# A change to a kernel

A Trainium2 kernel in raw Bass. Each change is traced through the code before it is run; then its result is given, and at the end why.

## The inputs

From the reference program:

~~~python
kernel_name = 'mk_decoder_preln_d1_seqx_r8_5bf762'
~~~

The reference program's inputs, by name, type and shape:

~~~text
x: float32 [32, 128, 128]
ctx_1024: float32 [32, 128, 128]
fside_Bx16xSxS2_0: float32 [32, 16, 128, 128]
fside_SxS2_0: float32 [128, 128]
mask_BxS2_bf0: bool [32, 128]
L0_attn_Wq: float32 [128, 128]
L0_attn_Wk: float32 [128, 128]
L0_attn_Wv: float32 [128, 128]
L0_attn_Wf: float32 [128, 256]
L0_attn_g_norm_w: float32 [32]
L0_attn_Wo: float32 [128, 128]
L0_xattn_Wq: float32 [128, 128]
L0_xattn_bq: float32 [128]
L0_xattn_Wk: float32 [128, 128]
L0_xattn_bk: float32 [128]
L0_xattn_Wv: float32 [128, 128]
L0_xattn_bv: float32 [128]
L0_xattn_Wo: float32 [128, 128]
L0_xattn_bo: float32 [128]
L0_ffn_wi: float32 [512, 128]
L0_ffn_bi: float32 [512]
L0_ffn_wo: float32 [128, 512]
L0_ffn_bo: float32 [128]
L0_ffn_lora_A: float32 [8, 16, 128]
L0_ffn_lora_B: float32 [8, 512, 16]
L0_ffn_gate_w: float32 [8, 128]
L0_ffn_gate_b: float32 [8]
~~~

## The kernel

This version passes the check below. Parts that the changes do not touch are left out, as marked.

~~~python
import concourse.bass as bass
from concourse import mybir
from contextlib import ExitStack
B, T, D = 32, 128, 128
GH, GK, GM = 4, 32, 64
XH, XD = 16, 8
XG = 4
NI = XH // XG
F, E, R = 512, 8, 16
FC = F // 128
PAIRS = B // 2
GROUP = 4
# ... lines 13 to 16 left out
def need(engine, semaphore, count):
    if isinstance(count, int) and count <= 0:
        return
    engine.wait_ge(semaphore, count)
# ... lines 21 to 29 left out
def decoder(nc, x, ctx_in, fside, amask, kmask, g_wq, g_wk, g_wv, g_wf, g_norm, g_wo,
# ... lines 31 to 35 left out
    with stack:
        def sb(name, shape, dt=fp32):
            return stack.enter_context(nc.sbuf_tensor(name, shape, dt))
        def sem(name):
            return stack.enter_context(nc.semaphore(name))
        X = sb("X", [128, B, D])
        ident = sb("ident", [128, 128])
# ... lines 43 to 45 left out
        stats = sb("stats", [128, GROUP, 6])
        meanvar = sb("meanvar", [128, GROUP, 2])
        vareps = sb("vareps", [128, GROUP])
        rstd = sb("rstd", [128, GROUP])
# ... lines 50 to 70 left out
        x_bias = sb("x_bias", [128, 128])
        in_head = sb("in_head", [128, XH])
        k_mask = sb("k_mask", [128, XG])
        half_mask = sb("half_mask", [128, 128])
        amask_sb = sb("amask_sb", [128, 128])
        kmask_sb = sb("kmask_sb", [128, B * 128], u8)
# ... lines 77 to 84 stand in the diff
        twos = sb("twos", [1, 128])
        f_bias = sb("f_bias", [128, 128])
        gb_sb = sb("gb_sb", [128, E])
        before = sb("before", [128, E, E])
        P = sb("c_P", [128, 2, XH, 128])
        spare = P[:].rearrange("p q (n c) t -> p (q n) c t", c=FC)
        x_w_raw, wi_raw, lb_raw, wo_raw, bi_wide, lb_in = (spare[:, k, :, :] for k in range(6))
        HIGH, LOW = 0, 1
        PASSES = ((HIGH, HIGH), (HIGH, LOW), (LOW, HIGH))
        NT = GROUP * 128
        xs = sb("xs", [128, 2, 2, NT], fp32r)
        um = sb("um", [128, 2, 2, 2, NT], fp32r)
# ... lines 97 to 101 left out
        def carve(shape):
            n = 1
            for k in shape[1:]:
                n *= k
            part = shared[:, at[0]:at[0] + n]
            at[0] += n
            assert at[0] <= SHARED
            names = "abcde"[:len(shape) - 1]
            if len(names) == 1:
                return part
            return part.rearrange(f"p ({' '.join(names)}) -> p {' '.join(names)}", **dict(zip(names, shape[1:])))
        banks = stack.enter_context(nc.psum_tensor("banks", [128, 8, 512], fp32))
# ... lines 114 to 127 left out
        s_wcopy = sem("transposed_weights_copied")
# ... lines 129 to 132 left out
        def bank(i):
            return banks[:, i, :]
# ... lines 135 to 137 left out
        def setup_sync(sp):
# ... lines 139 to 144 left out
            sp.dma_start(lb_in.rearrange("p c k -> p (c k)").rearrange("p (e n) -> p e n", e=E),
                         lora_b.rearrange("e (p c) r -> p e (c r)", c=FC)).then_inc(s_fw, 16)
            sp.dma_start(wo_raw, wo.rearrange("d (c f) -> d c f", c=FC)).then_inc(s_fw, 16)
            sp.dma_start(la_raw[:], lora_a.rearrange("e r d -> (e r) d")).then_inc(s_fw, 16)
            sp.dma_start(gw_raw[:], gate_w).then_inc(s_fw, 16)
            for c in range(FC):
                sp.dma_start(bi_col[:, c:c + 1], bi[c * 128:(c + 1) * 128, None]).then_inc(s_small, 16)
            sp.dma_start(fbo_row[:], bo[None, :]).then_inc(s_small, 16)
            sp.dma_start(gb_sb[:], gate_b[None, :].broadcast_to([128, E])).then_inc(s_small, 16)
# ... lines 154 to 159 left out
            sp.dma_start(kmask_sb[:], kmask.rearrange("b s -> (b s)")[None, :].broadcast_to([128, B * 128])).then_inc(s_km, 16)
# ... lines 161 to 167 left out
        GW, GO, XW, FW, SMALL = 16 * 4, 16 * 5, 16 * 9, 16 * 5, 16 * (FC + 2)
# ... lines 169 to 182 left out
        def setup_identity(pool):
            fill(pool, (minus_half, -0.5), (minus_one, -1.0), (slot_eps, GK * EPS), (eps_tile, EPS), (ident, 0.0))
            keep(pool, ident, ALU.not_equal, 0, [[-1, 128]], 1, other=1.0)
            pool.sem_inc(s_ident, 1)
        def setup_slot_masks(pool):
# ... lines 188 to 190 left out
            pool_step(pool, nc.gpsimd.tensor_scalar(tri_centred[0:T // 2, :], tri_centred[0:T // 2, :], -1.0 / GATE_DIV, None,
                                                    ALU.add))
# ... lines 193 to 201 left out
        def setup_lora(pool):
            pool.wait_ge(s_fw, FW)
            nc.gpsimd.tensor_copy(lb_raw.rearrange("p c (e r) -> p c e r", r=R),
                                  lb_in.rearrange("p c k -> p (c k)").rearrange("p (e c r) -> p c e r", e=E, c=FC)).then_inc(s_lb, 1)
        def setup_constants(pool):
            fill(pool, (ones, 1.0), (twos, 2.0), (vp, 0.0), (head_ones, 0.0), (in_head, 1.0), (before, 1.0))
            keep(pool, before, ALU.is_gt, 0, [[1, E], [-1, E]], 0)
# ... lines 209 to 215 left out
        def setup_tensor_0(pe):
            pe.wait_ge(s_xw, XW)
            turn_weights((bank(6)[:, 128 * i:128 * i + 128], x_w_raw[:, i, :], ident[:]) for i in range(4))
        def setup_tensor_1(pe):
            pe.wait_ge(s_fw, FW)
            turn_weights((bank(7)[:, 128 * c:128 * c + 128], wi_raw[:, c, :], ident[:]) for c in range(FC))
            turn_weights(((bank(3)[:, 0:128], la_raw[:], ident[:]), (bank(3)[:, 128:128 + E], gw_raw[:], ident[0:E, 0:E])))
            turn_weights((bank(5)[:, 128 * c:128 * c + 128], wo_raw[:, c, :], ident[:]) for c in range(FC))
            pe.wait_ge(s_lb, 1)
            places = bank(4).rearrange("k (p c) -> k c p", c=FC)
            turn_weights((places[:, c, :], lb_raw[:, c, :], ident[:]) for c in range(FC))
        def setup_tensor_2(pe):
            pe.wait_ge(s_const, 1)
            pe.wait_ge(s_wcopy, 4)
# ... lines 230 to 233 left out
            for c in range(FC):
                nc.tensor.matmul(bank(6)[:, 128:256], bi_wide[:, c, :], woT[:, c, :], start=(c == 0), stop=False)
            nc.tensor.matmul(bank(6)[:, 128:256], twos[:], fbo_row[:], start=False, stop=True).then_inc(s_wT, 1)
        def setup_vector_0(dve):
            dve.wait_ge(s_xw, XW)
            nc.vector.tensor_scalar(half_mask[:], amask_sb[:], 0.5, None, ALU.mult)
            nc.vector.tensor_scalar(bq_col[:], bq_raw[:], 0.5 * float(XD) ** -0.5, None, ALU.mult)
            nc.vector.tensor_copy(bv_wide[:], bv_col[:].broadcast_to([128, 128])).then_inc(s_dconst, 1)
            dve.wait_ge(s_small, SMALL)
            nc.vector.tensor_scalar(neg_bi[:], bi_col[:], -1.0, None, ALU.mult)
            nc.vector.tensor_copy(bi_wide, bi_col[:, :, None].broadcast_to([128, FC, 128])).then_inc(s_dconst, 1)
            dve.wait_ge(s_wT, 1)
            nc.vector.tensor_copy(x_wT[:].rearrange("p i d -> p (i d)"), bank(6)).then_inc(s_wcopy, 1)
# ... lines 247 to 254 stand in the diff
            dve.wait_ge(s_wT, 5)
            nc.vector.tensor_copy(lb_s[:, HIGH, :], bank(4)).then_inc(s_wcopy, 1)
            dve.wait_ge(s_wcopy, 2)
            nc.vector.tensor_tensor(wi_s[:, LOW, :], bank(7), wi_s[:, HIGH, :], ALU.subtract).then_inc(s_dconst, 1)
            dve.wait_ge(s_wcopy, 5)
            nc.vector.tensor_tensor(lb_s[:, LOW, :], bank(4), lb_s[:, HIGH, :], ALU.subtract).then_inc(s_dconst, 1)
            dve.wait_ge(s_const, 1)
            dve.wait_ge(s_go, GO)
            nc.vector.tensor_reduce(k_mask[:], in_head[:].rearrange("p (i j) -> p j i", j=XG), AX.X, ALU.add)
            nc.vector.tensor_scalar(g_wo_sb[:], g_wo_raw[:], g_norm_col[:], float(GK) ** 0.5, ALU.mult,
                                    ALU.mult).then_inc(s_dconst, 1)
        def setup_vector_2(dve):
            dve.wait_ge(s_wT, 6)
            nc.vector.tensor_copy(x_bias[:], bank(6)[:, 0:128])
            nc.vector.tensor_copy(f_bias[:], bank(6)[:, 128:256]).then_inc(s_wcopy, 1)
        xn = carve([128, 2, 128])
        xT = carve([128, 2, 2, 128])
# ... lines 272 to 278 left out
        lg = carve([128, 2 * GH, GM])
        mx = carve([128, 2 * GH])
# ... lines 281 to 295 left out
        G = {n: sem("g_" + n) for n in (
            "stats", "aggr", "vareps", "rstd", "lower", "neg", "xn", "xTp", "xT", "z", "abs", "exp1", "ln", "ls", "sig", "dec",
            "silu", "qbd", "csum", "eminus", "s", "sTp", "sT", "a", "am", "l", "vp", "v",
            "lgts", "mx", "shift", "p", "sum", "ri", "pe", "pp", "ppTp", "ppT", "b", "bm", "o", "un", "sq", "ss", "rt", "r",
            "onT", "y", "x1")}
        def bc(ap, n):
            return ap[:, None, :].broadcast_to([128, n, ap.shape[1]])
        def inner(ap, n):
            return ap[:, :, None].broadcast_to([128, ap.shape[1], n])
        def gsa_tensor(pe, t, par, gate, turn, intra, mix, finish, ahead, only=None):
            def x_turned():
                need(pe, G["xn"], t + 1)
                need(pe, G["sT"], t - 1)
                need(pe, G["rt"], t - 3)
                for b in range(2):
                    last = nc.tensor.transpose(bank(2)[:, 128 * b:128 * b + 128], xn[:, b, :], ident[:])
                last.then_inc(G["xTp"], 1)
            def queries_keys_gates():
                need(pe, G["xT"], t + 1)
                need(pe, G["silu"], t)
                both = xT[:, par, :, :].rearrange("p b t -> p (b t)")
                for w in range(2):
                    nc.tensor.matmul(bank(0)[:, 256 * w:256 * w + 256], g_wqkf[:, 128 * w:128 * w + 128], both, start=True, stop=True)
                for b in range(2):
                    last = nc.tensor.matmul(bank(1)[:, 256 * b:256 * b + 256], xT[:, par, b, :], g_wqkf[:, 256:512],
# ... lines 321 to 328 left out
            def values():
                p, q = t - 1, 1 - par
                need(pe, G["s"], p + 1)
                for b in range(2):
                    last = nc.tensor.matmul(bank(3)[:, 128 * b:128 * b + 128], xT[:, q, b, :], g_wv_sb[:], start=True, stop=True)
                last.then_inc(G["vp"], 1)
            def s_turned():
                p, q = t - 1, 1 - par
                need(pe, G["s"], p + 1)
                need(pe, G["xT"], upto(t + 1, PAIRS))
                need(pe, G["rt"], t - 3)
                for b in range(2):
                    for c in range(2):
                        i = 2 * b + c
                        last = nc.tensor.transpose(bank(2)[:, 128 * i:128 * i + 128], sp_[:, q, b, 128 * c:128 * c + 128], ident[:])
# ... lines 344 to 362 left out
            def weights_turned():
# ... lines 364 to 366 left out
                for b in range(2):
                    for c in range(2):
                        i = 2 * b + c
                        last = nc.tensor.transpose(bank(7)[:, 128 * i:128 * i + 128], pp[:, b, 128 * c:128 * c + 128], ident[:])
# ... lines 371 to 383 left out
            def outputs():
# ... lines 385 to 427 left out
        def gsa_normalise(act, p):
# ... lines 429 to 434 left out
            last.then_inc(G["xn"], 1)
        def gsa_scalar(act, t, par, gate, turn, intra, mix, finish, ahead, only=None):
            def x_turned():
                need(act, G["xTp"], t + 1)
                need(act, G["vp"], t - 1)
                nc.scalar.copy(xT[:, par, :, :], bank(2)[:, 0:256].rearrange("p (b t) -> p b t", b=2)).then_inc(G["xT"], 1)
            def absolutes():
                need(act, G["z"], t + 1)
                need(act, G["ls"], t)
                nc.scalar.activation(wk[:], banks[:, 0:2, :], ACT.Abs).then_inc(G["abs"], 1)
# ... lines 445 to 468 left out
            def s_turned():
# ... lines 470 to 472 left out
                nc.scalar.copy(spT[:, q, :, :, :].rearrange("p b c t -> p (b c t)"), bank(2)).then_inc(G["sT"], 1)
            def slot_exps():
                need(act, G["shift"], t - 1)
                nc.scalar.activation(lg[:], lg[:], ACT.Exp).then_inc(G["p"], 1)
            def weights_turned():
# ... lines 478 to 480 left out
                nc.scalar.copy(ppT[:, q, :, :, :].rearrange("p b c t -> p (b c t)"), bank(7)).then_inc(G["ppT"], 1)
            def outputs():
# ... lines 483 to 485 left out
                nc.scalar.copy(un[:, q, :], bank(6)[:, 0:256]).then_inc(G["un"], 1)
# ... lines 487 to 525 left out
        def gsa_stats(dve, p):
            need(dve, G["aggr"], 2 * p)
            for b in range(2):
                nc.vector.bn_stats(stats[:, b, :], X[:, 2 * p + b, :]).then_inc(G["stats"], 1)
            need(dve, G["neg"], p)
            hold(dve, G["stats"], 2 * p + 2, s_passed)
            for b in range(2):
                nc.vector.bn_aggr(meanvar[:, b, :], stats[:, b, :]).then_inc(G["aggr"], 1)
        def gsa_vector(dve, t, par, gate, turn, intra, mix, finish, ahead, only=None):
            def log_sigmoid():
# ... lines 536 to 539 left out
                nc.vector.scalar_tensor_tensor(LS[:].rearrange("p b n -> p (b n)"),
                                               banks[:, 0:2, :].rearrange("p b n -> p (b n)"), 0.0,
                                               wk[:].rearrange("p b n -> p (b n)"), ALU.min, ALU.subtract).then_inc(G["ls"], 1)
            def silu():
# ... lines 544 to 546 left out
                nc.vector.tensor_tensor(qkT[:, q, :, :, :].rearrange("p w b t -> p (w b t)"), bank(0), sg[:],
                                        ALU.mult).then_inc(G["silu"], 1)
            def slots():
# ... lines 550 to 553 left out
                nc.vector.scalar_tensor_tensor(sp_[:, q, :, :].rearrange("p b m -> p (b m)"),
                                               dec[:].rearrange("p b m -> p (b m)"), 1.0, bank(3),
                                               ALU.subtract, ALU.mult).then_inc(G["s"], 1)
            def causal_attention():
# ... lines 558 to 560 left out
                nc.vector.tensor_tensor(Am[:], banks[:, 4:6, :].rearrange("p a (h t) -> p (a h) t", t=128),
                                        bc(mask_a[:], 2 * GH), ALU.mult).then_inc(G["am"], 1)
            def slot_logits():
# ... lines 564 to 566 left out
                nc.vector.tensor_tensor(lgp, lgp, Ep[:, q, :, :].rearrange("p b (h m) -> p (b h) m", m=GM), ALU.mult).then_inc(G["lgts"], 1)
            def slot_maxima():
# ... lines 569 to 571 left out
                nc.vector.tensor_reduce(mx[:], lgp, AX.X, ALU.max).then_inc(G["mx"], 1)
                need(dve, G["mx"], p + 1)
                need(dve, G["pp"], p)
                nc.vector.tensor_tensor(lg[:], lgp, inner(mx[:], GM), ALU.subtract).then_inc(G["shift"], 1)
            def slot_sums():
# ... lines 577 to 579 left out
                nc.vector.tensor_reduce(rs[:], lg[:], AX.X, ALU.add).then_inc(G["sum"], 1)
# ... lines 581 to 585 left out
            def causal_mix():
# ... lines 587 to 589 left out
                nc.vector.tensor_tensor(Bm[:], banks[:, 6:8, :].rearrange("p a (h t) -> p (a h) t", t=128),
                                        bc(mask_b[:], 2 * GH), ALU.mult).then_inc(G["bm"], 1)
            def values():
# ... lines 593 to 596 left out
            def add_to_stream():
# ... lines 598 to 600 left out
                nc.vector.tensor_tensor(x1, bank(3)[:, 0:256].rearrange("p (b d) -> p b d", b=2), x1, ALU.add).then_inc(G["x1"], 1)
# ... lines 602 to 628 left out
        def gsa_rstd(pool, p):
# ... lines 630 to 632 left out
            nc.gpsimd.tensor_tensor(lower[:, 0:2], meanvar[:, 0:2, 0], minus_one[:, 0:2], ALU.mult).then_inc(G["lower"], 1)
            nc.gpsimd.tensor_tensor(vareps[:, 0:2], meanvar[:, 0:2, 1], eps_tile[:, 0:2], ALU.add).then_inc(G["vareps"], 1)
# ... lines 635 to 637 left out
            nc.gpsimd.tensor_tensor(rstd[:, 0:2], vareps[:, 0:2], minus_half[:, 0:2], ALU.pow).then_inc(G["rstd"], 1)
            need(pool, G["rstd"], p + 1)
            nc.gpsimd.tensor_tensor(neg_mean[:, 0:2], lower[:, 0:2], rstd[:, 0:2], ALU.mult).then_inc(G["neg"], 1)
        def gsa_pool(pool, t, par, gate, turn, intra, mix, finish, ahead, only=None):
            def heads_apart():
# ... lines 643 to 647 left out
                nc.gpsimd.tensor_tensor(qbd[:, q, :, :, :], queries, heads, ALU.mult).then_inc(G["qbd"], 1)
            def squares():
# ... lines 650 to 652 left out
                nc.gpsimd.tensor_tensor(sq[:], un[:, q, :], un[:, q, :], ALU.mult).then_inc(G["sq"], 1)
            def outputs_normalised():
# ... lines 655 to 657 left out
                nc.gpsimd.tensor_tensor(onT[:].rearrange("p b t -> p (b t)"), un[:, q, :], rr[:], ALU.mult).then_inc(G["onT"], 1)
            def slot_products():
# ... lines 660 to 662 left out
                nc.gpsimd.tensor_tensor(pp[:].rearrange("p b m -> p (b m)"), lg[:].rearrange("p h m -> p (h m)"),
                                        Ep[:, q, :, :].rearrange("p b m -> p (b m)"), ALU.mult).then_inc(G["pe"], 1)
            def slot_weights():
# ... lines 666 to 669 left out
                nc.gpsimd.tensor_tensor(slots, slots, inner(ri[:], GM), ALU.mult).then_inc(G["pp"], 1)
# ... lines 671 to 709 left out
        C = {n: sem("c_" + n) for n in (
            "stats", "aggr", "vareps", "rstd", "xn", "Tp", "T", "qkp", "q", "k", "kbd", "cm", "fm",
            "sc", "tt", "ex", "ln", "rc", "pt", "ptD", "ptA", "pv", "oT", "vp", "yp", "v", "x2")}
# ... lines 713 to 718 left out
        def x_tensor(pe, m, q, norm, project, scores, attend, finish, only=None):
# ... lines 720 to 730 left out
            def inputs_turned():
# ... lines 732 to 735 left out
                nc.tensor.transpose(bank(0)[:, 128:256], ctxb[:, q, :], ident[:]).then_inc(C["Tp"], 1)
# ... lines 737 to 741 left out
            def values():
# ... lines 743 to 745 left out
            def outputs():
# ... lines 747 to 791 left out
        def x_scalar(act, m, q, norm, project, scores, attend, finish, only=None):
            n = 2 * m + q
            o = 1 - q
            def exps(batch, par, i):
# ... lines 796 to 798 left out
                last.then_inc(C["ex"], 1)
            def inputs_turned():
                need(act, C["Tp"], n + 3)
                need(act, C["vp"], n + 1)
                nc.scalar.copy(xcT[:, q, :, :].rearrange("p w t -> p (w t)"), bank(0)[:, 0:256]).then_inc(C["T"], 1)
# ... lines 804 to 820 left out
            def weights_turned():
                need(act, C["pt"], 4 * n + 4)
                need(act, C["pv"], n - 1)
                nc.scalar.copy(PTs[:, q, 3, :], bank(3)).then_inc(C["ptA"], 1)
# ... lines 825 to 848 left out
        def x_vector(dve, m, q, norm, project, scores, attend, finish, only=None):
            n = 2 * m + q
            o = 1 - q
            def score(i):
# ... lines 853 to 855 left out
                for j in range(XG):
                    h = XG * i + j
                    last = nc.vector.tensor_tensor_reduce(out=P[:, o, h, :], in0=bank(score_banks(n + 1)[i])[:, 128 * j:128 * j + 128],
                                                          in1=fm[:, o, h, :], scale=-2.0, scalar=3.0e38, op0=ALU.add,
                                                          op1=ALU.min, accum_out=mn[:, o, h:h + 1])
                last.then_inc(C["tt"], 1)
            def statistics():
                need(dve, C["xn"], n + 3)
                need(dve, C["aggr"], n + 3)
                nc.vector.bn_stats(stats[:, 0, :], x_row(m, q, 3)).then_inc(C["stats"], 1)
            def aggregates():
                need(dve, C["vareps"], n + 3)
                hold(dve, C["stats"], n + 4, s_passed)
                nc.vector.bn_aggr(meanvar[:, 0, :], stats[:, 0, :]).then_inc(C["aggr"], 1)
            def normalise():
                need(dve, C["rstd"], n + 4)
                need(dve, C["Tp"], n + 3)
                nc.vector.tensor_scalar(xn2[:], x_row(m, q, 3), meanvar[:, 0, 0:1], rstd[:, 0:1],
                                        ALU.subtract, ALU.mult).then_inc(C["xn"], 1)
            def masks():
                need(dve, C["fm"], n + 3)
                km = kmask_sb[:, bass.ds((n + 3) * T, T)]
                nc.vector.scalar_tensor_tensor(cm[:], km, -3.0e38, half_mask[:], ALU.mult, ALU.add).then_inc(C["cm"], 1)
            def outputs():
# ... lines 880 to 882 left out
                nc.vector.tensor_tensor(oTs[:], bank(7)[:, 0:128], inv_den[:], ALU.mult).then_inc(C["oT"], 1)
# ... lines 884 to 887 left out
            def add_to_stream():
                need(dve, C["yp"], n)
                nc.vector.tensor_tensor(x_row(m, q, -1), bank(7)[:, 256:384], x_row(m, q, -1), ALU.add).then_inc(C["x2"], 1)
            def values():
# ... lines 892 to 906 left out
            if on(scores, "scores2"):
# ... lines 908 to 910 left out
            if on(scores, "scores3"):
                score(3)
            if on(finish, "outputs"):
                outputs()
            if on(attend, "turned2"):
# ... lines 916 to 918 left out
            if on(scores, "values"):
                values()
# ... lines 921 to 924 left out
        def x_pool(pool, m, q, norm, project, scores, attend, finish, only=None):
            n = 2 * m + q
            def roots():
                need(pool, C["aggr"], n + 4)
                need(pool, C["rstd"], n + 3)
                nc.gpsimd.tensor_tensor(vareps[:, 0:1], meanvar[:, 0, 1:2], eps_tile[:, 0:1], ALU.add).then_inc(C["vareps"], 1)
                need(pool, C["vareps"], n + 4)
                need(pool, C["xn"], n + 3)
                nc.gpsimd.tensor_tensor(rstd[:, 0:1], vareps[:, 0:1], minus_half[:, 0:1], ALU.pow).then_inc(C["rstd"], 1)
            def biases():
# ... lines 935 to 937 left out
                nc.gpsimd.tensor_tensor(fm[:, q, :, :], fs[:, q, :, :], bc(cm[:], XH), ALU.add).then_inc(C["fm"], 1)
            def keys_apart():
                need(pool, C["k"], n + 3)
                need(pool, C["sc"], 4 * n + 4)
                nc.gpsimd.tensor_tensor(kbd[:, q, :, :], bc(kx[:], XG), inner(k_mask[:], 128), ALU.mult).then_inc(C["kbd"], 1)
# ... lines 943 to 949 left out
        def x_peeled(step, n, *only):
            step(n // 2, n % 2, *(0 <= n + k < B for k in (3, 2, 1, 0, -1)), only or None)
        def x_loop(engine, step):
            for n in range(4, B - 4):
                x_peeled(step, n)
        def x_loads(sp):
            def load(m, q):
                n = 2 * m + q
                need(sp, C["Tp"], n - 1)
# ... lines 959 to 964 left out
            load(0, 0)
            load(0, 1)
            with sp.Fori(1, B // 2, 1) as m:
                load(m, 0)
                load(m, 1)
# ... lines 970 to 976 stand in the diff
        beats = carve([128, GROUP, E, E])
        ties = carve([128, GROUP, E, E])
        rank = carve([128, GROUP * E])
        top = carve([128, GROUP * E])
        den = carve([128, GROUP])
# ... lines 982 to 1026 stand in the diff
                                            stop=stop and k == len(PASSES) - 1, **also)
                return last
            p, o = t - 1, 1 - q
            def first(c):
                need(pe, M["x_low"], p + 1)
                need(pe, M["h"], FC * p + c - 1)
                product(bank(2 + c % 2), wi_s[:, :, 128 * c:128 * c + 128], xs[:, o, :, :], True, False)
                need(pe, M["um"], p + 1)
                product(bank(2 + c % 2), lb_s[:, :, 128 * c:128 * c + 128], um[:, o, 0, :, :], False, True).then_inc(M["i1"], 1)
            def second(c):
                need(pe, M["r1"], FC * p + c + 1)
                product(bank(2 + c % 2), lb_s[:, :, 128 * c:128 * c + 128], um[:, o, 1, :, :], False, True,
                        skip_group_check=True).then_inc(M["i2"], 1)
            def down_part(c):
                need(pe, M["h"], FC * p + c + 1)
                need(pe, M["out"], p)
                for b in range(GROUP):
                    last = nc.tensor.matmul(bank(LAST_BANKS[b])[:, 0:128], hT[:, c, 128 * b:128 * b + 128],
                                            woT[:, c, :], start=(c == 0), stop=(c == FC - 1))
                    if c == FC - 1:
                        last.then_inc(M["y"], 1)
            def down():
                need(pe, M["h"], FC * p + FC)
                need(pe, M["out"], p)
                for b in range(GROUP):
                    for c in range(FC):
                        last = nc.tensor.matmul(bank(7)[:, 128 * b:128 * b + 128], hT[:, c, 128 * b:128 * b + 128],
                                                woT[:, c, :], start=(c == 0), stop=(c == FC - 1))
                last.then_inc(M["y"], 1)
            if expert and not route:
# ... lines 1057 to 1065 left out
                for c in range(1, FC):
# ... lines 1067 to 1069 left out
            if on(route, "inputs"):
                x_turned()
            if on(expert, "first"):
                first(0)
            if on(route, "logits"):
                logits()
# ... lines 1076 to 1083 stand in the diff
                first(3)
# ... lines 1085 to 1091 stand in the diff
            t = 2 * m + q
            p = t - 1
            def relu(c):
                need(act, M["i1"], FC * p + c + 1)
                need(act, M["h"], FC * (p - 1) + c + 1)
                nc.scalar.activation(r1[:, c, :], bank(2 + c % 2), ACT.Relu, bias=bi_col[:, c:c + 1]).then_inc(M["r1"], 1)
            def x_turned():
                need(act, M["Tp"], t + 1)
                need(act, M["x_low"], t - 1)
                nc.scalar.copy(xT3[:, q, :], bank(1)).then_inc(M["xT"], 1)
            def x_high():
# ... lines 1103 to 1115 stand in the diff
                nc.scalar.activation(ex[:], lgt[:], ACT.Exp).then_inc(M["ex"], 1)
            on = named(only)
            if on(route, "inputs"):
                x_turned()
            if on(expert, "first"):
                relu(0)
            if on(route, "logits"):
                gate_exps()
# ... lines 1124 to 1134 stand in the diff
            def x3(k):
                g = t + k
                return X[:, GROUP * g:GROUP * g + GROUP, :] if isinstance(g, int) else X[:, bass.ds(GROUP * g, GROUP), :]
            def step(ins, name):
                ins.then_inc(M[name], 1)
                need(dve, M[name], t + 1)
            def statistics():
                need(dve, M["aggr"], GROUP * (t + 1))
                src = x3(1)
                for b in range(GROUP):
                    nc.vector.bn_stats(stats[:, b, :], src[:, b, :]).then_inc(M["stats"], 1)
                need(dve, M["vareps"], t + 1)
                hold(dve, M["stats"], GROUP * (t + 2), s_passed)
                for b in range(GROUP):
                    nc.vector.bn_aggr(meanvar[:, b, :], stats[:, b, :]).then_inc(M["aggr"], 1)
            def normalise():
                need(dve, M["rstd"], t + 2)
                need(dve, M["Tp"], t + 1)
                src = x3(1)
                for b in range(GROUP):
                    last = nc.vector.tensor_scalar(xn3[:, b, :], src[:, b, :], meanvar[:, b, 0:1], rstd[:, b:b + 1],
                                                   ALU.subtract, ALU.mult)
# ... lines 1157 to 1164 stand in the diff
                need(dve, M["ex"], t + 1)
                step(nc.vector.tensor_scalar(lgt[:], lgt[:], EXP_FLOOR, None, ALU.max), "fl")
                other = lgt[:, :, None, :].broadcast_to([128, GROUP, E, E])
                own = lgt[:, :, :, None].broadcast_to([128, GROUP, E, E])
                nc.vector.tensor_tensor(beats[:], other, own, ALU.is_gt).then_inc(M["gt"], 1)
                step(nc.vector.tensor_tensor(ties[:], other, own, ALU.is_equal), "eq")
                flat = before[:].rearrange("p e j -> p (e j)")[:, None, :].broadcast_to([128, GROUP, E * E])
                tf = ties[:].rearrange("p b e j -> p b (e j)")
                step(nc.vector.tensor_tensor(tf, tf, flat, ALU.mult), "eq2")
                need(dve, M["gt"], t + 1)
                step(nc.vector.tensor_tensor(beats[:], beats[:], ties[:], ALU.add), "sum")
# ... lines 1176 to 1187 stand in the diff
                nc.vector.tensor_reduce(num[:], top[:].rearrange("p (b e) -> p b e", e=E), AX.X, ALU.add).then_inc(M["num"], 1)
                step(nc.vector.tensor_reduce(den[:], ex[:], AX.X, ALU.add), "den")
                step(nc.vector.reciprocal(rden[:], den[:]), "rden")
                need(dve, M["num"], t + 1)
# ... lines 1192 to 1204 stand in the diff
                need(dve, M["y"], p)
                nc.vector.scalar_tensor_tensor(hT[:, c, :], bank(2 + c % 2), neg_bi[:, c:c + 1], r1[:, c, :],
                                               ALU.max, ALU.add).then_inc(M["h"], 1)
            def add_to_stream():
                old = x3(-1)
                need(dve, M["y"], p + 1)
                need(dve, M["added"], p + 1)
                need(dve, s_out[o], 16 * (m + q))
                for b in range(GROUP):
                    y = bank(7)[:, 128 * b:128 * b + 128]
                    if not route:
                        need(dve, M["y"], p + 1 + b)
                        y = bank(LAST_BANKS[b])[:, 0:128]
                    last = nc.vector.scalar_tensor_tensor(y3[:, o, b, :], y, vs[:, o, b:b + 1],
                                                          old[:, b, :], ALU.mult, ALU.add)
                    if not route:
                        last.then_inc(M["out"], 1)
                if route:
# ... lines 1223 to 1226 left out
            if on(route, "logits"):
                logits()
            if on(expert, "experts"):
                hidden(0)
            if on(route, "ranks"):
                ranks()
            if on(expert, "experts"):
                hidden(1)
            if on(route, "choices"):
                choices()
            if on(route, "gates"):
                gates()
            if on(expert, "experts"):
# ... lines 1240 to 1246 stand in the diff
                add_to_stream()
        def f_pool(pool, m, q, norm, route, expert, only=None):
            t = 2 * m + q
            def roots():
                need(pool, M["aggr"], GROUP * (t + 2))
                need(pool, M["rstd"], t + 1)
                nc.gpsimd.tensor_tensor(vareps[:], meanvar[:, :, 1], eps_tile[:, 0:GROUP], ALU.add).then_inc(M["vareps"], 1)
                need(pool, M["vareps"], t + 2)
                need(pool, M["xn"], t + 1)
                nc.gpsimd.tensor_tensor(rstd[:], vareps[:], minus_half[:, 0:GROUP], ALU.pow).then_inc(M["rstd"], 1)
# ... lines 1257 to 1265 stand in the diff
                nc.gpsimd.tensor_tensor(gated_bias[:], bc(f_bias[:], GROUP), inner(vs[:, q, :], 128), ALU.mult).then_inc(M["bias"], 1)
                need(pool, M["bias"], t + 1)
                x3 = X[:, bass.ds(GROUP * t, GROUP), :]
                nc.gpsimd.tensor_tensor(x3, x3, gated_bias[:], ALU.add).then_inc(M["added"], 1)
            on = named(only)
            if on(route, "inputs"):
# ... lines 1272 to 1279 stand in the diff
            tick(t // 2, t % 2, *(0 <= t + k < GROUPS for k in (1, 0, -1)), names or None)
        def f_loop(engine, tick):
            with engine.Fori(1, GROUPS // 2 - 1, 1) as m:
                tick(m, 0, True, True, True)
                tick(m, 1, True, True, True)
        def f_stores(sp):
# ... lines 1286 to 1302 left out
        def _(pool):
# ... lines 1304 to 1317 left out
            pool.wait_ge(G["xn"], PAIRS)
# ... lines 1319 to 1321 left out
            pool.wait_ge(s_wcopy, 6)
            pool.wait_ge(s_dconst, 5)
            x_peeled(cross, -2)
            gsa_peeled(gsa, PAIRS + 1, "outputs")
# ... lines 1326 to 1329 left out
            gsa_peeled(gsa, PAIRS + 2, "outputs", "squares")
            x_peeled(cross, 1)
            gsa_peeled(gsa, PAIRS + 3)
            for n in range(2, 4):
                x_peeled(cross, n)
            x_loop(pool, cross)
            for n in range(B - 4, B - 2):
                x_peeled(cross, n)
# ... lines 1338 to 1347 stand in the diff
            for t in range(GROUPS - 2, GROUPS + 1):
                f_peeled(experts, t)
        @blk.scalar
        def _(act):
            gsa = lambda *a: gsa_scalar(act, *a)
            cross = lambda *a: x_scalar(act, *a)
# ... lines 1354 to 1370 left out
            x_peeled(cross, -1, "inputs", "keys", "queries")
            gsa_peeled(gsa, PAIRS + 2, "turned")
            gsa_peeled(gsa, PAIRS + 1, "outputs")
            x_peeled(cross, -1, "exps0")
            x_peeled(cross, 0, "exps1", "exps2")
            gsa_peeled(gsa, PAIRS + 2, "outputs")
            x_peeled(cross, 0, "exps3", "inputs", "keys", "queries", "exps0", "turned3")
# ... lines 1378 to 1386 left out
            act.wait_ge(G["x1"], PAIRS)
            f_peeled(experts, -1)
            x_peeled(cross, B - 2, "exps1", "exps2", "exps3", "exps0", "sums")
            x_peeled(cross, B - 1, "exps1")
            x_peeled(cross, B - 2, "turned3")
            f_peeled(experts, 0, "inputs")
# ... lines 1393 to 1401 stand in the diff
        @blk.vector
        def _(dve):
            gsa = lambda *a: gsa_vector(dve, *a)
            cross = lambda *a: x_vector(dve, *a)
            experts = lambda *a: f_vector(dve, *a)
# ... lines 1407 to 1428 left out
            dve.wait_ge(G["xn"], PAIRS)
# ... lines 1430 to 1436 left out
            gsa_peeled(gsa, PAIRS + 1, "logits")
# ... lines 1438 to 1440 left out
            x_peeled(cross, -1, "statistics", "aggregates", "scores0", "scores1", "scores2", "scores3")
            gsa_peeled(gsa, PAIRS + 2, "mix")
            gsa_peeled(gsa, PAIRS + 1, "stream")
            x_peeled(cross, -1, "values", "normalise", "masks")
# ... lines 1445 to 1451 left out
            x_loop(dve, cross)
            for n in range(B - 4, B - 2):
                x_peeled(cross, n)
            dve.wait_ge(C["xn"], B)
            dve.wait_ge(C["x2"], 2 * GROUP)
# ... lines 1457 to 1463 stand in the diff
            f_peeled(experts, 0, "ranks", "choices")
            x_peeled(cross, B - 1, "turned1", "outputs", "turned2", "stream")
            f_peeled(experts, 0, "statistics")
            f_peeled(experts, 0, "inner", "normalise")
            x_peeled(cross, B, "outputs")
            f_peeled(experts, 0, "gates")
            f_peeled(experts, 1, "statistics")
            x_peeled(cross, B, "stream")
            dve.wait_ge(C["x2"], B)
            f_peeled(experts, 1, "logits", "experts", "ranks", "choices", "gates", "inner", "normalise")
            f_loop(dve, experts)
            for t in range(GROUPS - 2, GROUPS + 1):
                f_peeled(experts, t)
        @blk.tensor
        def _(pe):
# ... lines 1479 to 1487 left out
            pe.wait_ge(s_wcopy, 3)
            gsa_peeled(gsa, 1)
            setup_tensor_2(pe)
            pe.wait_ge(s_wcopy, 5)
            pe.wait_ge(s_dconst, 5)
            gsa_peeled(gsa, 2)
            pe.wait_ge(s_wcopy, 6)
# ... lines 1495 to 1502 left out
            gsa_peeled(gsa, PAIRS + 1, "logits", "mix")
            pe.wait_ge(G["shift"], PAIRS)
            pe.wait_ge(G["rt"], PAIRS - 2)
            x_peeled(cross, -1, "scores", "inputs", "queries")
            gsa_peeled(gsa, PAIRS + 2, "turned")
            gsa_peeled(gsa, PAIRS + 1, "outputs")
            x_peeled(cross, -1, "values")
            gsa_peeled(gsa, PAIRS + 2, "mix")
            gsa_peeled(gsa, PAIRS + 1, "project")
            gsa_peeled(gsa, PAIRS + 2, "outputs")
            pe.wait_ge(G["un"], PAIRS)
            x_peeled(cross, 0, "scores", "inputs", "turned0")
            pe.wait_ge(G["x1"], PAIRS - 2)
            x_peeled(cross, 0, "turned1", "queries", "turned2", "turned3", "values")
# ... lines 1517 to 1520 left out
            x_peeled(cross, 1, "turned0", "inputs", "turned1", "mix", "queries", "turned2", "turned3", "values", "outputs")
# ... lines 1522 to 1527 left out
            x_peeled(cross, 2, "turned0", "inputs")
            pe.wait_ge(G["x1"], PAIRS - 1)
            x_peeled(cross, 2, "turned1", "mix", "queries", "turned2", "turned3", "values", "outputs")
            pe.wait_ge(C["ptA"], 3)
            gsa_peeled(gsa, PAIRS + 3, "project")
            x_peeled(cross, 3, "scores", "turned0", "inputs")
            pe.wait_ge(G["x1"], PAIRS)
            x_peeled(cross, 3, "turned1", "mix", "queries", "turned2", "turned3", "values", "outputs")
            x_loop(pe, cross)
            for n in range(B - 4, B - 2):
                x_peeled(cross, n)
# ... lines 1539 to 1547 stand in the diff
            x_peeled(cross, B - 1, "outputs")
            x_peeled(cross, B - 1, "turned3")
            x_peeled(cross, B, "mix")
            f_peeled(experts, 1, "first")
            f_peeled(experts, 1, "inputs")
            x_peeled(cross, B, "outputs")
            f_peeled(experts, 1, "logits", "experts", "choices")
            pe.wait_ge(C["x2"], B)
            f_peeled(experts, 1, "down")
            f_loop(pe, experts)
            for t in range(GROUPS - 2, GROUPS + 1):
                f_peeled(experts, t)
# ... lines 1560 to 1563 left out
def kernel(**inputs):
# ... lines 1565 to 1570 left out
    for name in _INS:
        a = _np.ascontiguousarray(inputs[name])
# ... lines 1573 to 1578 left out
~~~

## The check

Each version is built for the chip and then run in the instruction-level simulator with its race detector on. The run must end, and the outputs must be finite and agree with the reference within bounds. A version can fail by a data race, a semaphore race, a deadlock, NaN or inf, wrong values, a read of memory that it has not written, or a refusal by the build. The simulator fills memory that was never written with NaN and refuses most reads of bytes that still belong to an earlier tile.

## Change 1, to the kernel above

~~~diff
--- before.py
+++ after.py
@@ -77,8 +77,8 @@
         la_raw = sb("la_raw", [128, 128])
         gw_raw = sb("gw_raw", [E, 128])
         woT = sb("woT", [128, FC, 128])
-        laT = sb("laT", [128, 128])
-        gwT = sb("gwT", [128, E])
+        WIDE = 128 + E
+        inner_gate = sb("lora_and_gate", [128, WIDE])
         bi_col = sb("bi_col", [128, FC])
         neg_bi = sb("neg_bi", [128, FC])
         fbo_row = sb("fbo_row", [1, 128])
@@ -247,8 +247,7 @@
             dve.wait_ge(s_wT, 2)
             nc.vector.tensor_copy(wi_s[:, HIGH, :], bank(7)).then_inc(s_wcopy, 1)
             dve.wait_ge(s_wT, 3)
-            nc.vector.tensor_copy(laT[:], bank(3)[:, 0:128])
-            nc.vector.tensor_copy(gwT[:], bank(3)[:, 128:128 + E]).then_inc(s_wcopy, 1)
+            nc.vector.tensor_copy(inner_gate[:], bank(3)[:, 0:WIDE]).then_inc(s_wcopy, 1)
         def setup_vector_1(dve):
             dve.wait_ge(s_wT, 4)
             nc.vector.tensor_copy(woT[:].rearrange("p i d -> p (i d)"), bank(5)).then_inc(s_wcopy, 1)
@@ -970,7 +969,6 @@
         at[0] = 0
         xn3 = carve([128, GROUP, 128])
         xT3 = carve([128, 2, NT])
-        uT = carve([128, NT])
         lgt = carve([128, GROUP, E])
         rmx = carve([128, GROUP])
         ex = carve([128, GROUP, E])
@@ -982,45 +980,44 @@
         rden = carve([128, GROUP])
         num = carve([128, GROUP])
         vs = carve([128, 2, GROUP])
-        hot = carve([128, 2, GROUP, E * R])
+        chosen = carve([128, 2, GROUP, E * R])
         r1 = carve([128, FC, NT])
         hT = carve([128, FC, NT])
-        us = carve([128, 2, NT]).bitcast(fp32r)
+        sel = carve([128, 2, GROUP * E])
         y3 = carve([128, 2, GROUP, 128])
         gated_bias = carve([128, GROUP, 128])
         assert at[0] <= late
         M = {n: sem("f_" + n) for n in (
-            "stats", "aggr", "vareps", "rstd", "xn", "Tp", "xT", "lg", "up", "uT", "l0", "mx", "sh", "ex", "fl", "gt", "eq",
-            "eq2", "sum", "rank", "top", "et", "num", "den", "rden", "vs", "hot1", "hot", "hp", "um", "i1", "r1", "i2", "h",
+            "stats", "aggr", "vareps", "rstd", "xn", "Tp", "xT", "lg", "l0", "mx", "sh", "ex", "fl", "gt", "eq",
+            "eq2", "sum", "rank", "top", "et", "num", "den", "rden", "vs", "first_sel", "sel", "chosen", "chosen_T", "um", "i1", "r1", "i2", "h",
             "y", "out", "bias", "added",
-            "x_high", "x_low", "u_high", "u_low")}
+            "x_high", "x_low", "u_high")}
         s_out = [sem(f"stored{i}") for i in range(2)]
         LAST_BANKS = (7, 0, 4, 1)
+        turned_gate = banks[:, 0:2, :].rearrange("p a n -> p (a n)").rearrange("p (b w) -> p b w", b=GROUP)
+        u_tokens = turned_gate[:, :, 0:E * R]
+        gate_logits = turned_gate[:, :, E * R:WIDE]
         def f_tensor(pe, m, q, norm, route, expert, only=None):
             t = 2 * m + q
             def x_turned():
                 need(pe, M["xn"], t + 1)
-                need(pe, M["uT"], t)
+                need(pe, M["chosen"], t)
                 for b in range(GROUP):
                     last = nc.tensor.transpose(bank(1)[:, 128 * b:128 * b + 128], xn3[:, b, :], ident[:])
                 last.then_inc(M["Tp"], 1)
             def logits():
                 need(pe, M["xT"], t + 1)
-                need(pe, M["l0"], t)
                 for b in range(GROUP):
-                    last = nc.tensor.matmul(bank(4)[:, E * b:E * b + E], xT3[:, q, 128 * b:128 * b + 128], gwT[:],
+                    last = nc.tensor.matmul(turned_gate[:, b, 0:WIDE], xT3[:, q, 128 * b:128 * b + 128], inner_gate[:],
                                             start=True, stop=True)
                 last.then_inc(M["lg"], 1)
-            def lora_inner():
-                need(pe, M["xT"], t + 1)
-                nc.tensor.matmul(bank(1), laT[:], xT3[:, q, :], start=True, stop=True).then_inc(M["up"], 1)
-            def choices_turned():
-                need(pe, M["hot"], t + 1)
+            def chosen_turned():
+                need(pe, M["chosen"], t + 1)
                 need(pe, M["um"], t)
                 for w in range(2):
                     for b in range(GROUP):
-                        last = nc.tensor.transpose(bank(5 + w)[:, 128 * b:128 * b + 128], hot[:, w, b, :], ident[:])
-                last.then_inc(M["hp"], 1)
+                        last = nc.tensor.transpose(bank(5 + w)[:, 128 * b:128 * b + 128], chosen[:, w, b, :], ident[:])
+                    last.then_inc(M["chosen_T"], 1)
             def product(out, weight, moving, start, stop, **also):
                 for k, (a, b) in enumerate(PASSES):
                     last = nc.tensor.matmul(out, weight[:, a, :], moving[:, b, :], start=start and k == 0,
@@ -1076,8 +1073,6 @@
             if on(expert, "experts"):
                 second(0)
                 first(1)
-            if on(route, "logits"):
-                lora_inner()
             if on(expert, "experts"):
                 second(1)
                 first(2)
@@ -1085,7 +1080,7 @@
                 second(2)
                 second(3)
             if on(route, "choices"):
-                choices_turned()
+                chosen_turned()
             if on(expert, "down"):
                 down()
         def f_scalar(act, m, q, norm, route, expert, only=None):
@@ -1103,13 +1098,11 @@
                 need(act, M["xT"], t + 1)
                 need(act, M["i1"], FC * (t - 1))
                 nc.scalar.copy(xs[:, q, HIGH, :], xT3[:, q, :]).then_inc(M["x_high"], 1)
-            def lora_inner():
-                need(act, M["up"], t + 1)
-                need(act, M["u_low"], t)
-                nc.scalar.copy(uT[:], bank(1)).then_inc(M["uT"], 1)
-                need(act, M["uT"], t + 1)
-                need(act, M["um"], t)
-                nc.scalar.copy(us[:, HIGH, :], uT[:]).then_inc(M["u_high"], 1)
+            def chosen_high():
+                need(act, M["i2"], FC * (t - 1))
+                for w in range(2):
+                    need(act, M["chosen_T"], 2 * t + w + 1)
+                    nc.scalar.copy(um[:, q, w, HIGH, :], bank(5 + w)).then_inc(M["u_high"], 1)
             def gate_exps():
                 need(act, M["sh"], t + 1)
                 need(act, M["den"], t)
@@ -1124,11 +1117,12 @@
             if on(expert, "experts"):
                 relu(1)
             if on(route, "logits"):
-                lora_inner()
                 x_high()
             if on(expert, "experts"):
                 relu(2)
                 relu(3)
+            if on(route, "inner"):
+                chosen_high()
         def f_vector(dve, m, q, norm, route, expert, only=None):
             t = 2 * m + q
             p, o = t - 1, 1 - q
@@ -1157,8 +1151,7 @@
                 last.then_inc(M["xn"], 1)
             def logits():
                 need(dve, M["lg"], t + 1)
-                step(nc.vector.tensor_tensor(lgt[:], bank(4)[:, 0:GROUP * E].rearrange("p (b e) -> p b e", e=E),
-                                             bc(gb_sb[:], GROUP), ALU.add), "l0")
+                step(nc.vector.tensor_tensor(lgt[:], gate_logits, bc(gb_sb[:], GROUP), ALU.add), "l0")
                 step(nc.vector.tensor_reduce(rmx[:], lgt[:], AX.X, ALU.max), "mx")
                 step(nc.vector.tensor_tensor(lgt[:], lgt[:], inner(rmx[:], E), ALU.subtract), "sh")
             def ranks():
@@ -1176,12 +1169,14 @@
                 step(nc.vector.tensor_reduce(rank[:], beats[:].rearrange("p b e j -> p (b e) j"), AX.X, ALU.add), "rank")
             def choices():
                 need(dve, M["rank"], t + 1)
-                need(dve, M["hp"], t)
-                wide = inner(rank[:], R)
-                h0 = hot[:, 0, :, :].rearrange("p b (e r) -> p (b e) r", r=R)
-                h1 = hot[:, 1, :, :].rearrange("p b (e r) -> p (b e) r", r=R)
-                step(nc.vector.tensor_scalar(h0, wide, 0.0, None, ALU.is_equal), "hot1")
-                nc.vector.scalar_tensor_tensor(h1, wide, 1.0, h0, ALU.is_equal, ALU.subtract).then_inc(M["hot"], 1)
+                step(nc.vector.tensor_scalar(sel[:, 0, :], rank[:], 0.0, None, ALU.is_equal), "first_sel")
+                step(nc.vector.scalar_tensor_tensor(sel[:, 1, :], rank[:], 1.0, sel[:, 0, :], ALU.is_equal, ALU.subtract), "sel")
+                need(dve, M["chosen_T"], 2 * t)
+                u = u_tokens.rearrange("p b (e r) -> p b e r", r=R)
+                for w in range(2):
+                    only_w = sel[:, w, :].rearrange("p (b e) -> p b e", e=E)[:, :, :, None].broadcast_to([128, GROUP, E, R])
+                    last = nc.vector.tensor_tensor(chosen[:, w, :, :].rearrange("p b (e r) -> p b e r", r=R), u, only_w, ALU.mult)
+                last.then_inc(M["chosen"], 1)
             def gates():
                 step(nc.vector.tensor_scalar(top[:], rank[:], 2.0, None, ALU.is_lt), "top")
                 step(nc.vector.tensor_tensor(top[:], top[:], ex[:].rearrange("p b e -> p (b e)"), ALU.mult), "et")
@@ -1192,13 +1187,11 @@
                 need(dve, M["out"], t - 1)
                 need(dve, M["bias"], t - 1)
                 nc.vector.tensor_tensor(vs[:, q, :], num[:], rden[:], ALU.mult).then_inc(M["vs"], 1)
-            def chosen_inner():
-                need(dve, M["hp"], t + 1)
-                need(dve, M["u_low"], t + 1)
+            def chosen_low():
                 need(dve, M["i2"], FC * (t - 1))
                 for w in range(2):
-                    for part in (HIGH, LOW):
-                        last = nc.vector.tensor_tensor(um[:, q, w, part, :], bank(5 + w), us[:, part, :], ALU.mult)
+                    need(dve, M["u_high"], 2 * t + w + 1)
+                    last = nc.vector.tensor_tensor(um[:, q, w, LOW, :], bank(5 + w), um[:, q, w, HIGH, :], ALU.subtract)
                 last.then_inc(M["um"], 1)
             def hidden(c):
                 need(dve, M["i2"], FC * p + c + 1)
@@ -1240,7 +1233,7 @@
                 hidden(2)
                 hidden(3)
             if on(route, "inner"):
-                chosen_inner()
+                chosen_low()
             if on(norm, "normalise"):
                 normalise()
             if on(expert, "experts"):
@@ -1257,9 +1250,6 @@
             def x_low():
                 need(pool, M["x_high"], t + 1)
                 nc.gpsimd.tensor_tensor(xs[:, q, LOW, :], xT3[:, q, :], xs[:, q, HIGH, :], ALU.subtract).then_inc(M["x_low"], 1)
-            def u_low():
-                need(pool, M["u_high"], t + 1)
-                nc.gpsimd.tensor_tensor(us[:, LOW, :], uT[:], us[:, HIGH, :], ALU.subtract).then_inc(M["u_low"], 1)
             def output_bias():
                 need(pool, M["vs"], t + 1)
                 need(pool, M["added"], t)
@@ -1272,8 +1262,6 @@
                 x_low()
             if on(norm, "roots"):
                 roots()
-            if on(route, "inner"):
-                u_low()
             if on(route, "bias"):
                 output_bias()
         def f_peeled(tick, t, *names):
@@ -1338,10 +1326,9 @@
             pool.wait_ge(C["xn"], B)
             f_peeled(experts, -1)
             x_peeled(cross, B - 2)
-            pool.wait_ge(M["hot"], 1)
-            f_peeled(experts, 0, "inner")
+            pool.wait_ge(M["chosen"], 1)
+            f_peeled(experts, 0, "inputs")
             f_peeled(experts, 0, "roots")
-            f_peeled(experts, 0, "inputs")
             f_peeled(experts, 0, "bias")
             f_peeled(experts, 1)
             f_loop(pool, experts)
@@ -1393,9 +1380,10 @@
             x_peeled(cross, B - 1, "exps2")
             f_peeled(experts, 0, "logits")
             x_peeled(cross, B - 1, "exps3", "sums", "turned3")
+            f_peeled(experts, 0, "inner")
             x_peeled(cross, B)
             f_peeled(experts, 1, "first")
-            f_peeled(experts, 1, "inputs", "logits", "experts")
+            f_peeled(experts, 1, "inputs", "logits", "experts", "inner")
             f_loop(act, experts)
             for t in range(GROUPS - 2, GROUPS + 1):
                 f_peeled(experts, t)
@@ -1457,7 +1445,9 @@
             f_peeled(experts, -1, "statistics")
             x_peeled(cross, B - 2, "scores0", "turned0", "scores1", "turned1")
             f_peeled(experts, -1, "normalise")
-            x_peeled(cross, B - 2, "scores2", "scores3", "outputs", "turned2", "values")
+            x_peeled(cross, B - 2, "scores2", "scores3")
+            x_peeled(cross, B - 2, "values")
+            x_peeled(cross, B - 2, "outputs", "turned2")
             f_peeled(experts, 0, "logits")
             x_peeled(cross, B - 2, "stream")
             x_peeled(cross, B - 1, "turned0")
@@ -1539,9 +1529,10 @@
             x_peeled(cross, B - 2, "scores", "turned0", "turned1", "mix", "turned2", "turned3", "values")
             pe.wait_ge(C["tt"], 4 * B - 2)
             f_peeled(experts, 0, "inputs")
+            pe.wait_ge(C["v"], B)
+            f_peeled(experts, 0, "logits")
             x_peeled(cross, B - 1, "turned0")
             x_peeled(cross, B - 2, "outputs")
-            f_peeled(experts, 0, "logits")
             x_peeled(cross, B - 1, "turned1", "mix", "turned2")
             pe.wait_ge(C["tt"], 4 * B)
             f_peeled(experts, 0, "choices")
~~~

### Trace

1. Hunks in order.
   - SBUF: `laT` and `gwT` become `inner_gate` [128,136], filled by one copy from `bank(3)[:, 0:WIDE]`.
   - Carve: `uT` and `us` go, `hot` becomes `chosen`, `sel` [128,2,32] is added.
   - Semaphores: `up`, `uT`, `hot1`, `hot`, `hp`, `u_low` go; `first_sel`, `sel`, `chosen`, `chosen_T` come.
   - PE: `logits` writes `turned_gate` in banks 0 and 1; `lora_inner` goes; `chosen_turned` increments once per `w`.
   - ACT: `chosen_high` copies banks 5 and 6 into `um` HIGH at the tick's end.
   - DVE: `logits` reads `gate_logits`; `choices` builds `sel`, then `chosen`; `chosen_low` writes `um` LOW.
   - Pool: `u_low` goes; the peeled tick 0 runs inputs, then roots.
   - Peeled DVE moves `values` before `outputs`, `turned2`; peeled PE adds `pe.wait_ge(C["v"], B)` and moves `logits` before `turned0`.

2. Setup. The PE transposes fill `bank(3)[:, 0:128]` and `[128:136]`, and `WIDE` is 136, so the copy reads exactly written columns. One `s_wcopy` increment replaced the one on the second copy, so the counts 3, 4, 5 and 6 stand. `inner_gate` is complete before any expert tick.

3. Shape of the new matmul. `turned_gate[:, b, :]` starts at columns 0 and 256 of bank 0, and 0 and 256 of bank 1; the last ends at 392. Each output of 136 fp32 stays in one bank. Stationary is d by tokens, moving is d by 136, so the output is u for 128 columns and gate logits for 8. Do two `start=True` matmuls in one bank damage each other? The Trainium skill states that the first-matmul flag clears written-bits, not data, and each output here is one complete matmul. No sum is broken.

4. Does `logits` overwrite bank 1 while ACT copies xT from it? It waits `need(pe, M["xT"], t + 1)`, which follows that copy. The removed `need(pe, M["l0"], t)` guarded the old logits bank. Now xT t+1 follows Tp t+1, which follows `need(pe, M["chosen"], t)`. At t=1 that is 1: tick 0's DVE products have read u from both banks, and the `step` on "l0" closed the logits read earlier. At t=5 it is 5. Both reads of banks 0 and 1 precede any overwrite.

5. The last tick, `route` false, uses `LAST_BANKS` 7, 0, 4, 1. Could `down_part` meet a late read of banks 0 or 1? PE itself passed `need(pe, M["chosen"], t + 1)` in `chosen_turned` at the last routed tick, so those reads are finished.

6. New DVE operands. `u` is in PSUM and `only_w` in SBUF, so there is one PSUM input, which the skill allows. The three free dims [4,8,16] match the rank of the existing `ties`/`own` instruction. `sel[:, 0, :]` and `sel[:, 1, :]` are each followed by a wait through `step`. The second half is (rank==1) minus (rank==0), as `h1` was, so `second` still replaces the first choice by the second. Values agree.

7. `chosen` reuse. DVE writes it at tick t after `need(dve, M["chosen_T"], 2 * t)`: 0, 2, ..., with two increments per tick. That covers both transposes of the previous tick. On PE, `need(pe, M["um"], t)` protects banks 5 and 6; um follows DVE's subtraction, which follows `u_high`, so both readers are done.

8. Do ACT and DVE meet in one bank? ACT reads bank 5 after chosen_T 2t+1; DVE reads bank 5 only after u_high 2t+1, and bank 6 after 2t+2. While DVE reads bank 5, ACT may read bank 6, and PE may write 6 while ACT reads 5. The banks differ each time.

9. `um` slot q was last read by group t-2. Both `need(act, M["i2"], FC * (t - 1))` and the DVE copy of it cover `second(3)` of that group: at t=2 the count is 4. Readers wait `need(pe, M["um"], p + 1)`, behind HIGH and LOW. An fp32r HIGH from an ACT copy and a DVE subtraction into LOW both have printed forms in `xs` and `wi_s`. The transposed u is the same split that was taken before masking.

10. Cycle in a steady tick? ACT ends with `chosen_high`, needing PE `chosen_turned`, which is after `second(3)`. That needs relu(3), earlier on ACT, and chosen from DVE `choices`, which sits after hidden(1). hidden(2) and hidden(3) do not need `chosen_high`; `chosen_low` follows them. PE `first` of the next tick needs um, produced without any later PE work. No loop of waits.

11. Peeled tick 0. Pool now blocks first on x_high 1, which ACT's `f_peeled(experts, 0, "logits")` gives after `gate_exps`; that rests on DVE logits 0, which needs no further pool root. roots(0) then needs aggr 8 from DVE's statistics 0, whose vareps 1 came from the pool's tick -1. ACT "inner" follows "turned3" of B-1; PE reaches that turned3 after "choices" 0 and "outputs" B-1, neither visibly waiting for um 1. DVE's `inner` comes after its stream of B-1. Open.

12. `pe.wait_ge(C["v"], B)`: `values` belongs to the `scores` flag, so step -1 gives 1 and step B-2 gives B, with no later producer. DVE now issues it right after scores3, and PE's "values" of B-2 was issued before this wait. Could the moved DVE `values` wait on its own later `turned2` through PE? The waits in the PE and DVE `values` bodies are left out; nothing printed shows such a dependence.

13. Cross use of banks 0 and 1 at this handover. `values` follows all four scores on the DVE queue, so score reads precede v = B. Inputs and queries of `B - 2` are not issued. Between logits 0 and choices 0, PE runs turned0, outputs, turned1, mix, turned2; printed banks of that phase are 3 and 7, the banks of turned0 to turned2 are left out. Bank 1 already had to survive this stretch in the older order; bank 0 is the new exposure.

14. Removed carve bytes: 512 + 1024 elements leave, 64 arrive, so the region shrinks and `assert at[0] <= late` holds. Each new buffer is written before it is read. xT3 slot q is rewritten after Tp t+3, behind PE's logits on the in-order matmul stream, and after x_low t+1.

15. Weighing. No printed line yields a race, a count error, an illegal operand or unwritten bytes. The riskiest access is the matmul into bank 0 during the cross-attention tail, closed as far as printed by `pe.wait_ge(C["v"], B)`, and in the steady loop by `need(pe, M["chosen"], t)`. The forecast is a pass, the remaining doubt being the unprinted banks and waits of that tail.

Verdict before the run: it passes the check (chance of passing: 79 in 100).

### Result

The version passed the check.

## Why change 1 passed

A near version failed with a data race:

~~~text
PsumBankConflict: PSUM bank conflict (core 0): PE WRITE(banks) and the earlier DVE READ(banks) both use PSUM bank 0, partitions 0-31, and nothing orders them: the earlier instruction is DVE instruction #1620 and engine PE is only synchronized with DVE instructions through #1619.
Prior Instruction I-5410 : DVE TensorCopy wait:S[c_pv]>=30 out=[dt.float32@c_vpad_set+640:[[1280, 128], [40, 16], [1, 8]]] in=[dt.float32@banks_set+128:[[4096, 128], [1, 128]]]  update:S[c_v]++1
[cut]
~~~

From that version to this one:

~~~diff
--- before.py
+++ after.py
@@ -1446,5 +1446,7 @@
             x_peeled(cross, B - 2, "scores0", "turned0", "scores1", "turned1")
             f_peeled(experts, -1, "normalise")
-            x_peeled(cross, B - 2, "scores2", "scores3", "outputs", "turned2", "values")
+            x_peeled(cross, B - 2, "scores2", "scores3")
+            x_peeled(cross, B - 2, "values")
+            x_peeled(cross, B - 2, "outputs", "turned2")
             f_peeled(experts, 0, "logits")
             x_peeled(cross, B - 2, "stream")
@@ -1528,7 +1530,8 @@
             pe.wait_ge(C["tt"], 4 * B - 2)
             f_peeled(experts, 0, "inputs")
+            pe.wait_ge(C["v"], B)
+            f_peeled(experts, 0, "logits")
             x_peeled(cross, B - 1, "turned0")
             x_peeled(cross, B - 2, "outputs")
-            f_peeled(experts, 0, "logits")
             x_peeled(cross, B - 1, "turned1", "mix", "turned2")
             pe.wait_ge(C["tt"], 4 * B)
~~~

The place most easily broken is the handover from cross attention to expert tick 0. Change 1 puts the gate logits into `turned_gate`, that is `banks[:, 0:2, :]`, so the PE `logits` now writes bank 0. The last cross-attention `values` copy on DVE also reads bank 0.

`pe.wait_ge(C["v"], B)` keeps it right. `values` runs under `scores`, for steps -1 to B-2. That is B calls at one increment each, so a count of 32 means the last bank 0 copy has completed.

The near version has no such wait. Its PE issued `logits` after "turned0" and "outputs", and its DVE ran `values` after "outputs", "turned2". Its message names the DVE TensorCopy with `wait:S[c_pv]>=30` and `update:S[c_v]++1`, reading `banks_set+128`. That is step B-2 = 30, bank 0 columns 128 to 255. PE was synchronised only through #1619, one short of #1620. The PE write is likely the `logits` matmul, whose first output covers columns 0 to 135; its line is cut.

The rule comes from the message and the Trainium skill's PSUM page: two engines on one bank and quadrant must be ordered by a semaphore, whichever columns they touch. Moving `values` ahead on DVE posts the count sooner; whether the wait alone would pass is not run.

On a chip. No chip run of this version is shown, and a pass in the simulator leaves that open.

The trace in hindsight. Step 13 decided it, with step 15: bank 0 as "the new exposure" in the cross-attention tail, closed by the wait on `C["v"]`. The near version's message confirms that bank. Step 13 speaks of score reads; the read that the run caught is the `values` copy itself, which posts the count.

One detail of step 11 is wrong: the pool does not block first on x_high 1, because `pool.wait_ge(M["chosen"], 1)` stands before its tick 0 calls. That wait rests on DVE `choices` 0, which needs no further pool root, so the step's conclusion is unchanged. Recounted: `v` reaches B at step B-2; 512 + 1024 elements leave and 64 arrive; outputs end at column 392; `i2` is 4 at t=2.

Steps 11, 12 and 13 rested on left-out waits and banks. In the simulator the pass settles the open cycle of step 11, the possible wait of the moved `values` in step 12, and the unseen banks of step 13.

To carry over. When a change moves a result into a PSUM bank that an earlier phase still uses, find that phase's last reader on another engine and check that the first new write waits for a count that covers that reader, its own or a later one, not only for earlier reads on its queue.
